# A change to a kernel

A Trainium2 kernel in Tile for eight cores. Each change is traced through the code before it is run; then its result is given, and at the end why.

## The inputs

From the reference program:

~~~python
kernel_name = 'mk_perceiver_d1_seqx_r8_4dff60'
~~~

The reference program's inputs, by name, type and shape, before any split over the cores:

~~~text
x: bfloat16 [64, 64, 128]
ctx_1024: bfloat16 [64, 128, 128]
L0_xattn_Wq: bfloat16 [128, 128]
L0_xattn_bq: bfloat16 [128]
L0_xattn_Wk: bfloat16 [128, 128]
L0_xattn_bk: bfloat16 [128]
L0_xattn_Wv: bfloat16 [128, 128]
L0_xattn_bv: bfloat16 [128]
L0_xattn_Wo: bfloat16 [128, 128]
L0_xattn_bo: bfloat16 [128]
L0_xattn_gamma: bfloat16 [128]
L0_xattn_beta: bfloat16 [128]
L0_attn_Wq: bfloat16 [128, 128]
L0_attn_bq: bfloat16 [128]
L0_attn_Wk: bfloat16 [128, 128]
L0_attn_bk: bfloat16 [128]
L0_attn_Wv: bfloat16 [128, 128]
L0_attn_bv: bfloat16 [128]
L0_attn_Wo: bfloat16 [128, 128]
L0_attn_bo: bfloat16 [128]
L0_ffn_shared_w1: bfloat16 [512, 128]
L0_ffn_shared_w2: bfloat16 [128, 512]
L0_ffn_experts_w1: bfloat16 [8, 512, 128]
L0_ffn_experts_w2: bfloat16 [8, 128, 512]
L0_ffn_gate_w: bfloat16 [8, 128]
~~~

## The kernel

This version passes the check below. Parts that the changes do not touch are left out, as marked.

~~~python
import numpy as np
import ml_dtypes
from contextlib import ExitStack
import concourse.bass as bass
from concourse import mybir
BF = mybir.dt.bfloat16
F32 = mybir.dt.float32
ACT = mybir.ActivationFunctionType
OP = mybir.AluOpType
AX = mybir.AxisListType
def input_shard_spec():
    return {
        "x": (("core_a", "core_b", "hbm"), None, None),
        "ctx_1024": (("core_a", "core_b", "hbm"), None, None),
    }
LAT = {
    ("P", "D"): 190, ("P", "A"): 90, ("P", "P"): 0,
    ("D", "P"): 120, ("D", "A"): 130, ("D", "D"): 60, ("D", "G"): 150,
    ("A", "P"): 90, ("A", "D"): 110, ("A", "A"): 60, ("A", "G"): 150,
    ("G", "A"): 150, ("G", "D"): 150, ("G", "P"): 150, ("G", "G"): 60,
    ("X", "P"): 50, ("X", "A"): 50, ("X", "D"): 50, ("X", "G"): 50,
}
SOFT = 9000
FILL = 0.9
WARM = 5000
class Sched:
    def __init__(self, banks):
        self.ops = []
        self.writer = {}
        self.readers = {}
        self.banks = banks
    def op(self, eng, cost, fn, r="", w="", alloc=None, kind=None, bonus=0, mode=None, tab=None, at=None, alt=None, fix=0):
        r = r.split()
        w = w.split()
        i = len(self.ops)
        o = dict(i=i, eng=eng, cost=cost, fn=fn, r=r, w=w, alloc=alloc, kind=kind, bonus=bonus, mode=mode, tab=tab, at=at, alt=[(eng, cost, fn)] + (alt or []), fix=fix)
        deps = set()
        for n in r:
            if n not in self.writer:
                raise KeyError(n)
            deps |= set(self.writer[n])
        for n in w:
            self.writer.setdefault(n, [])
            if eng != "X" and n in r:
                deps |= set(self.readers.get(n, []))
                self.writer[n] = [i]
            else:
                self.writer[n] = self.writer[n] + [i]
        for n in r:
            if n not in w:
                self.readers.setdefault(n, []).append(i)
        deps.discard(i)
        o["deps"] = deps
        self.ops.append(o)
        return i
    def prepare(self):
        ops = self.ops
        n = len(ops)
        self.succ = succ = [[] for _ in range(n)]
        for o in ops:
            for d in o["deps"]:
                succ[d].append(o["i"])
        self.prio = prio = [0.0] * n
        for o in reversed(ops):
            best = 0
            for s in succ[o["i"]]:
                soft = "lastexp" in o["w"] and "lastexp" in ops[s]["r"]
                o["bonus"] = max(o["bonus"], ops[s]["bonus"] - (SOFT if soft else 0))
                best = max(best, prio[s] + LAT.get((o["eng"], ops[s]["eng"]), 0))
            prio[o["i"]] = best + o["cost"]
        self.users = users = {}
        for o in ops:
            for m in set(o["r"] + o["w"]):
                users.setdefault(m, []).append(o["i"])
        self.alloc_names = {o["alloc"] for o in ops if o["alloc"]}
    def run(self, noise, beta, f=1.0):
# ... lines 77 to 92 left out
        while rdy:
            cands = []
            for i, dep in rdy.items():
# ... lines 96 to 98 left out
                if o["alloc"]:
                    opts = [b for b in self.banks if (self.banks[b] == o["kind"] or (o["kind"] == "ep" and self.banks[b] == "sm")) and owner[b] is None]
                    if not opts:
                        continue
                    bank = min(opts, key=lambda b: (bfree[b], b))
                    tb = max(tb, bfree[bank])
                pick = None
                for k, (e, c, _) in enumerate(o["alt"]):
                    t = tb
                    for pe, pend in dep:
                        t = max(t, pend + LAT.get((pe, e), 0))
                    for m in o["r"]:
                        if m in lastread and lastread[m][0] != e:
                            t = max(t, lastread[m][1] + 60)
                    if e != "X":
                        t = max(t, free[e])
                        if e == "P" and o["mode"] != pmode:
                            t += 100
                    if pick is None or t + c < pick[0] + pick[1]:
                        pick = (t, c, e, k)
                cands.append((pick[0], i, bank, pick[2], pick[3]))
            if not cands:
                return None
            t0, i0, _, eng, k0 = min(cands)
            lim = t0 + ops[i0]["alt"][k0][1]
            t, i, bank, eng, k = max((c for c in cands if c[3] == eng and c[0] <= lim), key=lambda c: (prio[c[1]] - beta * (c[0] - t0), -c[1]))
            o = ops[i]
            del rdy[i]
            cost = o["alt"][k][1]
            start[i] = t
            end[i] = t + cost
            chosen[i] = k
            if eng != "X":
                free[eng] = end[i]
            if eng == "P":
                pmode = o["mode"]
            if o["alloc"]:
                owner[bank] = o["alloc"]
                bankof[o["alloc"]] = bank
            for m in set(o["r"] + o["w"]):
                if m in left:
                    if m in o["r"]:
                        lastread[m] = (eng, end[i])
                    left[m] -= 1
                    if left[m] == 0:
                        b = bankof[m]
                        owner[b] = None
                        bfree[b] = max(end[j] for j in users[m]) + 150
            order.append(i)
            for s in succ[i]:
                ndep[s] -= 1
                if ndep[s] == 0:
                    rdy[s] = [(ops[d]["alt"][chosen[d]][0], end[d]) for d in ops[s]["deps"]]
        if len(order) != n:
            return None
        order.sort(key=lambda i: (start[i], i))
        for i in range(n):
            ops[i]["start"] = start[i]
            ops[i]["bank"] = bankof.get(ops[i]["alloc"])
            ops[i]["eng"], ops[i]["cost"], ops[i]["fn"] = ops[i]["alt"][chosen[i]]
        return max(end), [dict(ops[i]) for i in order]
    def search(self, iters):
        self.prepare()
        n = len(self.ops)
        best = None
        rng = np.random.default_rng(1)
        cur = np.zeros(n)
        grid = [(f, beta) for f in (0.0, 0.1, 0.2, 0.3, 0.4, 0.5, 0.7, 1.0) for beta in (0.0, 0.5, 1.0, 2.0, 4.0)]
        for k in range(iters):
            if k < len(grid):
                nz = np.zeros(n)
                f, beta = grid[k]
            else:
                mask = rng.random(n) < 0.1
                nz, beta = cur + mask * rng.normal(0, 900, n), bb
                f = bf_
            r = self.run(nz, beta, f)
            if r and (best is None or r[0] <= best[0]):
                best = r
                cur, bb, bf_ = nz, beta, f
        print("SEARCH", bb, bf_)
        return best
def kernel(tc, ins, outs):
    nc = tc.nc
    out = outs[0]
    NP = 4
    SC = 8.0 ** -0.5
    SA = 128.0 ** -0.5
    bf = ml_dtypes.bfloat16
    qi = np.arange(128)[:, None]
    ki = np.arange(128)[None, :]
    ident_np = np.eye(128)
    cen_np = np.eye(128) - 1.0 / 128
    cm_np = np.where((qi // 64 == ki // 64) & (ki <= qi), 0.0, -1e30)
    m4_np = (qi % 32) // 8 == np.arange(4)[None, :]
    cst_d = nc.inline_tensor(np.concatenate([ident_np, cen_np, cm_np, m4_np], axis=1).astype(bf), name="cst_tab")
    with ExitStack() as es:
        cp = es.enter_context(tc.tile_pool(name="const", bufs=1))
        pp = es.enter_context(tc.tile_pool(name="psum", bufs=1, space=bass.MemoryType.PSUM))
        tiles = {}
        def T(name, shape=None, dtype=BF):
            if name not in tiles:
                tiles[name] = cp.tile(shape, dtype, name=name)
            return tiles[name]
        P = {}
        banks = {"B0": "big", "B1": "big", "s0": "sm", "s1": "sm", "s2": "sm", "s3": "ep"}
        S = Sched(banks)
        def mm(o, l, r, start=True, stop=True, **k):
            nc.tensor.matmul(o, l, r, start=start, stop=stop, **k)
        V, A, G = nc.vector, nc.scalar, nc.gpsimd
        xs = [T(f"x{h}", [128, 2, 128]) for h in range(2)]
        cst = T("cst", [128, 388])
        ident = cst[:, 0:128]
        cen = cst[:, 128:256]
        cmask = cst[:, 256:384]
        wq, wk, wo = [T(n, [128, 128]) for n in ("wq", "wk", "wo")]
        awq, awk, awv = [T(n, [128, 128]) for n in ("awq", "awk", "awv")]
        browA = T("browA", [2, 128])
        browB = T("browB", [15, 128])
        nc.scalar.preload_act_table_set("natural_log_exp_and_others")
        def arrive(t, name):
            S.op("X", 0, None, w=name, at=t)
        xr = ins["x"][:, :, :].rearrange("(t b) s d -> (b s) t d", b=2)
        ctxT = {h: T("ctxTall", [128, 1024])[:, h * 512 : (h + 1) * 512] for h in range(2)}
        wvT = T("wvT", [128, 128])
        awoT = T("awoT", [128, 128])
        sp_loads = [
            ("x0", xs[0][:], xr[:, 0:2], 2600, False),
            ("ctxT", T("ctxTall")[:], ins["ctx_1024"][:, :, :].rearrange("b s d -> (b s) d"), 4000, True),
            ("x1", xs[1][:], xr[:, 2:4], 4650, False),
# ... lines 229 to 245 left out
        for c in range(4):
            tl.append((f"w2s{c}", T("w2Tall")[:, c, 8], ins["L0_ffn_shared_w2"][:, c * 128 : (c + 1) * 128], 10000 + 500 * c))
        for g in range(2):
            tl.append((f"w1e{g}", T("w1Tall")[:, 4 * g : 4 * g + 4].rearrange("p e h -> p (e h)"), ins["L0_ffn_experts_w1"][4 * g : 4 * g + 4, :, :].rearrange("e h d -> (e h) d"), 14000 + 4000 * g))
            for c in range(4):
                tl.append((f"w2e{g}{c}", T("w2Tall")[:, c, 4 * g : 4 * g + 4].rearrange("p e d -> p (e d)"), ins["L0_ffn_experts_w2"][4 * g : 4 * g + 4, :, c * 128 : (c + 1) * 128].rearrange("e d f -> (e d) f"), 15000 + 4000 * g + 500 * c))
        def row(n):
            return ins[n][:].rearrange("(o d) -> o d", o=1)
        pool_loads = [(browA[0:1, :], row("L0_xattn_bq")), (browA[1:2, :], row("L0_xattn_bk"))]
        for i, n in enumerate(["L0_xattn_bv", "L0_xattn_bo", "L0_attn_bq", "L0_attn_bv", "L0_attn_bo", "L0_xattn_gamma", "L0_xattn_beta"]):
            pool_loads.append((browB[i : i + 1, :], row(n)))
        pool_loads.append((browB[7:15, :], ins["L0_ffn_gate_w"][:, :]))
        for n, t in [(l[0], l[3]) for l in sp_loads + act_loads + tl]:
            arrive(t, n)
        arrive(4000, "browA")
        arrive(7200, "browB")
        eps = T("eps", [128, 1], F32)
        mhalf = T("mhalf", [128, 2], F32)
        m4f = T("m4f", [128, 4], F32)
        colA = T("colA", [128, 2], F32)
        vxm = T("vxm", [128, 8, 16, 9])
        vx = [vxm[:, 4 * h : 4 * h + 4] for h in range(2)]
        zero = T("zero", [128, 512])
        S.op("D", 200, lambda: V.memset(zero[:], 0.0), w="zero", bonus=20000)
        warm = pp.tile([128, 512], F32, name="warm", tag="s3")
        def filler(n):
            while n > 0:
                k = min(n, 4)
                mm(warm[:, 0 : 128 * k], zero[:, 0:128], zero[:, 0 : 128 * k])
                n -= k
        S.op("P", 3400, lambda: filler(32), r="zero", w="warm", mode="f", bonus=20000)
        onec = T("onec", [128, 1])
        def f_memsets():
            V.memset(onec[:], 1.0)
            V.memset(eps[:], 1e-5)
            V.memset(mhalf[:], -0.5)
            for h in range(2):
                V.memset(vx[h][:, :, :, 8:9], 1.0)
        S.op("D", 300, f_memsets, w="eps vxo0 vxo1")
        S.op("D", 65, lambda: V.tensor_copy(m4f[:], cst[:, 384:388]), r="cst", w="m4f")
        def ps_name(n, dtype=F32):
            if "keep" in P:
                P[n] = P["keep"]
                return P[n]
            b = P["@" + n]
            shape = [128, 1024] if (banks[b] == "big" or dtype == BF) else [128, 512]
            P[n] = pp.tile(shape, dtype, name=n, tag=b)
            return P[n]
        def alloc(n, dtype=F32):
            return ps_name(n, dtype)
        HB = 8000
        def bonus(h):
            return HB if h == 0 else 0
        def stats(p, src, mv, key_in, key_out, b):
            st = T(f"st_{key_out}", [128, 6], F32)
            S.op("D", 202, lambda: V.bn_stats(st[:], src), r=key_in, w=f"st_{key_out}", bonus=b)
            S.op("D", 75, lambda: V.bn_aggr(mv, st[:]), r=f"st_{key_out}", w=key_out, bonus=b)
        xwT = {}
        def wtrans(n, src, b):
            def f():
                t = alloc(f"p_{n}T", BF)
                nc.tensor.transpose(t[:, 0:128], src[:], ident)
            S.op("P", 107, f, r=f"{n} cst", w=f"p_{n}T", alloc=f"p_{n}T", kind="sm", mode="f", bonus=b)
            dst = T(f"{n}T", [128, 128])
            S.op("A", 240, lambda: A.copy(dst[:], P[f"p_{n}T"][:, 0:128]), r=f"p_{n}T", w=f"{n}T", bonus=b)
            xwT[n] = dst
        wtrans("wk", wk, HB)
        wtrans("wq", wq, HB)
        def fA():
            t = alloc("p_colA", BF)
            nc.tensor.transpose(t[:, 0:2], browA[:], ident[0:2, 0:2])
        S.op("P", 60, fA, r="browA cst", w="p_colA", alloc="p_colA", kind="sm", mode="k", bonus=HB)
        S.op("D", 65, lambda: V.tensor_copy(colA[:], P["p_colA"][:, 0:2]), r="p_colA", w="colA", bonus=HB)
        kT, xhT, q4 = {}, {}, {}
        kTm = T("kTm", [128, 1024])
        q4m = T("q4m", [128, 4, 512])
        for h in range(2):
            b = bonus(h)
            mv = T(f"mv{h}", [128, 2, 2], F32)
            for i in range(2):
                stats(None, xs[h][:, i, :], mv[:, i, :], f"x{h}", f"mv{h}{i}", b)
            ln = T(f"ln{h}", [128, 2], F32)
            r1 = T(f"rstd{h}", [128, 2], F32)
            S.op("A", 190, lambda h=h, ln=ln, mv=mv: A.activation(ln[:], mv[:, :, 1], ACT.Ln, bias=eps[:, 0:1]), r=f"mv{h}0 mv{h}1 eps", w=f"ln{h}", bonus=b, tab="e")
            S.op("A", 110, lambda h=h, ln=ln, r1=r1: A.activation(r1[:], ln[:], ACT.Exp, scale=-0.5), r=f"ln{h}", w=f"rstd{h}", bonus=b, tab="e")
            xh = T(f"xh{h}", [128, 2, 128])
            for i in range(2):
                S.op("D", 230, lambda i=i, h=h, xh=xh, mv=mv, r1=r1: V.tensor_scalar(xh[:, i, :], xs[h][:, i, :], mv[:, i, 0:1], r1[:, i : i + 1], op0=OP.subtract, op1=OP.mult), r=f"x{h} rstd{h}", w=f"xh{h}{i}", bonus=b,
                     alt=[("G", 763, lambda i=i, h=h, xh=xh, mv=mv, r1=r1: G.tensor_scalar(xh[:, i, :], xs[h][:, i, :], mv[:, i, 0:1], r1[:, i : i + 1], op0=OP.subtract, op1=OP.mult))])
            def fx(h=h, xh=xh):
                t = alloc(f"p_xhT{h}", BF)
                for i in range(2):
                    nc.tensor.transpose(t[:, i * 128 : (i + 1) * 128], xh[:, i, :], ident)
            S.op("P", 214, fx, r=f"xh{h}0 xh{h}1 cst", w=f"p_xhT{h}", alloc=f"p_xhT{h}", kind="sm", mode="f", bonus=b)
            xhT[h] = T(f"xhT{h}", [128, 256])
            S.op("D", 200, lambda h=h: V.tensor_copy(xhT[h][:], P[f"p_xhT{h}"][:, 0:256]), r=f"p_xhT{h}", w=f"xhT{h}", bonus=b,
                 alt=[("A", 265, lambda h=h: A.copy(xhT[h][:], P[f"p_xhT{h}"][:, 0:256]))])
            def fk(h=h):
                t = alloc(f"p_k{h}")
                mm(t[:], xwT["wk"][:], ctxT[h])
            S.op("P", 330, fk, r="wkT ctxT", w=f"p_k{h}", alloc=f"p_k{h}", kind="sm", mode="f", bonus=b)
            kT[h] = kTm[:, 512 * h : 512 * h + 512]
            S.op("A", 571, lambda h=h: A.activation(kT[h][:], P[f"p_k{h}"][:], ACT.Identity, bias=colA[:, 1:2]), r=f"p_k{h} colA", w=f"kT{h}", bonus=b,
                 alt=[("D", 658, lambda h=h: V.tensor_scalar(kT[h][:], P[f"p_k{h}"][:], colA[:, 1:2], None, op0=OP.add))])
            def fq(h=h):
                t = alloc(f"p_q{h}")
                mm(t[:, 0:256], xwT["wq"][:], xhT[h][:])
            S.op("P", 215, fq, r=f"wqT xhT{h}", w=f"p_q{h}", alloc=f"p_q{h}", kind="sm", mode="f", bonus=b)
            q4[h] = q4m[:, :, 256 * h : 256 * h + 256]
            qT = T(f"qT{h}", [128, 256])
            S.op("D", 392, lambda h=h, qT=qT: V.tensor_scalar(qT[:], P[f"p_q{h}"][:, 0:256], colA[:, 0:1], None, op0=OP.add), r=f"p_q{h} colA", w=f"qT{h}", bonus=b)
            for j in range(4):
                S.op("D", 196, lambda h=h, j=j, qT=qT: V.tensor_scalar(q4[h][:, j, :], qT[:], m4f[:, j : j + 1], None, op0=OP.mult), r=f"qT{h} m4f", w=f"q4{h}{j}", bonus=b,
                     alt=[("A", 350, lambda h=h, j=j, qT=qT: A.mul(q4[h][:, j, :], qT[:], m4f[:, j : j + 1]))])
            def fv(h=h):
                t = alloc(f"p_v{h}")
                for i in range(4):
                    mm(t[:, i * 128 : (i + 1) * 128], ctxT[h][:, i * 128 : (i + 1) * 128], wvT[:])
            S.op("P", 428, fv, r="wvT ctxT", w=f"p_v{h}", alloc=f"p_v{h}", kind="sm", mode="f", bonus=b)
            S.op("D", 600, lambda h=h: V.tensor_copy(vx[h][:, :, :, 0:8], P[f"p_v{h}"][:].rearrange("p (b h d) -> p b h d", b=4, h=16)), r=f"p_v{h} vxo{h}", w=f"vx{h}", bonus=b,
                 alt=[("A", 560, lambda h=h: A.copy(vx[h][:, :, :, 0:8], P[f"p_v{h}"][:].rearrange("p (b h d) -> p b h d", b=4, h=16)))])
        colb = T("colb", [128, 15])
        bv = T("bv", [128, 1], F32)
        def fB():
            t = alloc("p_colB", BF)
            nc.tensor.transpose(t[:, 0:15], browB[:], ident[0:15, 0:15])
        S.op("P", 60, fB, r="browB cst", w="p_colB", alloc="p_colB", kind="sm", mode="k")
        S.op("D", 70, lambda: V.tensor_copy(colb[:], P["p_colB"][:, 0:15]), r="p_colB", w="colb")
        S.op("D", 70, lambda: V.tensor_copy(bv[:], P["p_colB"][:, 0:1]), r="p_colB", w="bv")
        def sel(i):
            return ident[0:15, i : i + 1].to_broadcast([15, 128])
        def fgb():
            t = alloc("p_gb")
            mm(t[:, 0:128], sel(5), browB[:])
            mm(t[:, 128:256], sel(6), browB[:])
            mm(t[:, 256:384], sel(4), browB[:])
        S.op("P", 330, fgb, r="browB cst", w="p_gb", alloc="p_gb", kind="sm", mode="k")
        gb = T("gb", [128, 384], F32)
        S.op("A", 430, lambda: A.copy(gb[:], P["p_gb"][:, 0:384]), r="p_gb", w="gb", alt=[("D", 465, lambda: V.tensor_copy(gb[:], P["p_gb"][:, 0:384]))])
        def fwo():
            t = alloc("p_wo")
            mm(t[:, 0:128], wo[:], cen)
            mm(t[:, 128:256], colb[:, 1:2].to_broadcast([128, 128]), cen)
        S.op("P", 214, fwo, r="wo cst colb", w="p_wo", alloc="p_wo", kind="sm", mode="f")
        wob = T("wob", [128, 2, 256])
        S.op("A", 300, lambda: A.copy(wob[:, 0, :], P["p_wo"][:, 0:256]), r="p_wo", w="wobA", alt=[("D", 330, lambda: V.tensor_copy(wob[:, 0, :], P["p_wo"][:, 0:256]))])
# ... lines 392 to 395 left out
            S.op("G", 600, lambda h=h: G.tensor_tensor(xb[h][:], xs[h][:], gb[:, 128:256].unsqueeze(1).to_broadcast([128, 2, 128]), op=OP.add), r=f"x{h} gb", w=f"xb{h}")
        def fm():
            t = alloc("p_m")
            mm(t[:, 0:128], awq[:], awk[:])
            mm(t[:, 128:129], awk[:], colb[:, 2:3])
            mm(t[:, 256:384], awv[:], awoT[:])
            mm(t[:, 384:512], colb[:, 3:4].to_broadcast([128, 128]), awoT[:])
# ... lines 403 to 412 left out
        x1, x2, x3T, lgs, m8 = {}, {}, {}, {}, {}
        def ln_scale(key, src, dst, n, h, b, scale=1.0):
            l = T(f"l_{key}", [128, 2], F32)
            S.op("A", 190, lambda: A.activation(l[:], src, ACT.Ln, scale=scale, bias=eps[:, 0:1]), r=n, w=f"l_{key}", bonus=b, tab="e")
            S.op("A", 100, lambda: A.activation(dst[:], l[:], ACT.Exp, scale=-0.5), r=f"l_{key}", w=f"r_{key}" + (" lastexp" if key == "30" else ""), bonus=b, tab="e")
        def ln_any(key, src, dst, n, h, b, scale=1.0):
            if key != "31":
                return ln_scale(key, src, dst, n, h, b, scale)
            l = T(f"l_{key}", [128, 2], F32)
            S.op("D", 70, lambda: V.tensor_scalar(l[:], src, scale, 1e-5, op0=OP.mult, op1=OP.add), r=n, w=f"l_{key}", bonus=b)
            S.op("G", 505, lambda: G.tensor_tensor(dst[:], l[:], mhalf[:], op=OP.pow), r=f"l_{key} eps", w=f"r_{key}", bonus=b)
        def silu_table():
            S.op("A", 1400, lambda: A.activation(scr[:], eps[:], ACT.Tanh), r="lastexp eps", w="silutab", bonus=HB + 6000, tab="s")
        scr = T("scr", [128, 1], F32)
        def xattn(h):
            b = bonus(h)
            pair = [2 * h, 2 * h + 1]
            for i, p in enumerate(pair):
                bp = b + (400 if i == 0 else 0)
                ex[p] = T(f"ex{p}", [128, 4, 512])
                for gg in range(2):
                    n = f"p_s{p}{gg}"
                    def fs(gg=gg, n=n, h=h, i=i):
                        s = alloc(n)
                        for bb in range(2):
                            for g in range(2):
                                Gr = gg * 2 + g
                                B = 2 * i + bb
                                mm(s[:, g * 512 + bb * 256 : g * 512 + (bb + 1) * 256],
                                   kT[h][32 * Gr : 32 * Gr + 32, B * 128 : (B + 1) * 128],
                                   q4[h][32 * Gr : 32 * Gr + 32, :, B * 64 : (B + 1) * 64],
                                   tile_position=(32 * Gr, 0))
# ... lines 445 to 447 left out
                def fo(p=p, n=n, h=h, i=i):
                    t = alloc(n)
                    o = t[:, 0:144].rearrange("p (h d) -> p h d", h=16)
                    for hd in range(16):
                        for bb in range(2):
                            c0 = bb * 256 + (hd % 4) * 64
                            mm(o[bb * 64 : (bb + 1) * 64, hd, :], ex[p][:, hd // 4, c0 : c0 + 64], vx[h][:, 2 * i + bb, hd, :], tile_position=(0, 64 * bb))
                S.op("P", 910, fo, r=f"ex{p}0 ex{p}1 vx{h}", w=n, alloc=n, kind="sm", mode="c", bonus=bp)
                rc = T("rcall", [128, 64], F32)[:, p * 16 : (p + 1) * 16]
                a = T(f"a{p}", [128, 16, 8])
                def o3(n):
                    return P[n][:, 0:144].rearrange("p (h d) -> p h d", h=16)
                S.op("D", 165, lambda n=n, rc=rc: V.reciprocal(rc, o3(n)[:, :, 8]), r=n, w=f"rc{p}", bonus=bp)
                S.op("D", 202, lambda n=n, rc=rc, a=a: V.tensor_tensor(a[:], o3(n)[:, :, 0:8], rc.unsqueeze(2).to_broadcast([128, 16, 8]), op=OP.mult), r=f"{n} rc{p}", w=f"a{p}", bonus=bp)
        def rest(h):
            b = bonus(h)
            pair = [2 * h, 2 * h + 1]
            def ftr2(name, src):
                def f():
                    t = alloc(name, BF)
                    for i in range(2):
                        nc.tensor.transpose(t[:, i * 128 : (i + 1) * 128], src[i], ident)
                return f
            def evac2(name, dst, key, b):
                S.op("D", 198, lambda: V.tensor_copy(dst[:], P[name][:, 0:256]), r=name, w=key, bonus=b,
                     alt=[("A", 265, lambda: A.copy(dst[:], P[name][:, 0:256]))])
            S.op("P", 215, ftr2(f"p_aT{h}", [T(f"a{p}")[:].rearrange("p h d -> p (h d)") for p in pair]), r=f"a{pair[0]} a{pair[1]}", w=f"p_aT{h}", alloc=f"p_aT{h}", kind="sm", mode="f", bonus=b)
            aT = T(f"aT{h}", [128, 256])
            S.op("D", 265, lambda h=h, aT=aT: V.tensor_scalar(aT[:], P[f"p_aT{h}"][:, 0:256], bv[:, 0:1], None, op0=OP.add), r=f"p_aT{h} bv", w=f"aT{h}", bonus=b,
                 alt=[("A", 358, lambda h=h, aT=aT: A.activation(aT[:], P[f"p_aT{h}"][:, 0:256], ACT.Identity, bias=bv[:, 0:1]))])
            n = f"p_y{h}"
            def fy(n=n, aT=aT):
                t = alloc(n)
                for i in range(2):
                    mm(t[:, i * 256 : (i + 1) * 256], ident, wob[:, :, 128:256], start=True, stop=False)
                    mm(t[:, i * 256 : (i + 1) * 256], aT[:, i * 128 : (i + 1) * 128], wob[:, :, 0:128], start=False, stop=True)
            S.op("P", 850, fy, r=f"aT{h} wobA wobB", w=n, alloc=n, kind="sm", mode="f", bonus=b)
            ss = T(f"ss{h}", [128, 2], F32)
            for i in range(2):
                sq = T(f"sq{h}{i}", [128, 128])
                S.op("A", 290, lambda n=n, sq=sq, ss=ss, i=i: A.activation(sq[:], P[n][:, i * 256 : i * 256 + 128], ACT.Square, accum_out=ss[:, i : i + 1]), r=n, w=f"ss{h}", bonus=b)
            r1 = T(f"r1{h}", [128, 2], F32)
# ... lines 490 to 496 left out
            ln_any(f"2{h}", mv2[:, :, 1], r2, f"mv2{pair[0]} mv2{pair[1]}", h, b)
            def norm(dst, src, mv, rr, i, key, rkeys, b):
                f = lambda e: lambda: e.tensor_scalar(dst[:], src[:], mv[:, i, 0:1], rr[:, i : i + 1], op0=OP.subtract, op1=OP.mult)
                S.op("D", 256, f(V), r=rkeys, w=key, bonus=b)
            xh2 = [T(f"xh2{p}", [128, 128]) for p in pair]
# ... lines 502 to 507 left out
            def fz(n=n, x2T=x2T):
                t = alloc(n)
                mm(t[:, 0:256], mt[:], x2T[:])
            def fvo(n=n, x2T=x2T):
                t = alloc(n.replace("z", "u"))
                for i in range(2):
                    mm(t[:, i * 128 : (i + 1) * 128], x2T[:, i * 128 : (i + 1) * 128], mvo[:])
# ... lines 515 to 523 left out
            def fss(n=n, tT=tT, x2T=x2T):
                t = alloc(n)
                for i in range(2):
                    c = slice(i * 128, (i + 1) * 128)
                    mm(t[:, c], ident, cmask, start=True, stop=False)
                    mm(t[:, c], tT[:, c], x2T[:, c], start=False, stop=True)
            S.op("P", 430, fss, r=f"tT{h} x2T{h}", w=n, alloc=n, kind="sm", mode="f", bonus=b)
            nmx = T(f"nmx{h}", [128, 2], F32)
            S.op("D", 331, lambda n=n, nmx=nmx, h=h: V.tensor_reduce(nmx[:], P[n][:, 0:256].rearrange("p (a b) -> p a b", a=2), AX.X, OP.max, negate=True), r=n, w=f"nmx{h}", bonus=b)
            pr = [T(f"pr{p}", [128, 128]) for p in pair]
            for i, p in enumerate(pair):
# ... lines 535 to 539 left out
            def fy2(n=n, prT=prT, vo=vo):
                t = alloc(n)
                for i in range(2):
                    mm(t[:, i * 129 : (i + 1) * 129], prT[:, i * 128 : (i + 1) * 128], vo[:, i, 0:129])
# ... lines 544 to 560 left out
            n = f"p_lg{h}"
            lgs[h] = T(f"lgs{h}", [128, 2, 8], F32)
            m8[h] = T(f"m8{h}", [128, 2, 8], F32)
            def flg(n=n, h=h):
                t = alloc(n)
                for i in range(2):
                    mm(t[:, i * 8 : (i + 1) * 8], x3T[h][:, i * 128 : (i + 1) * 128], colb[:, 7:15])
            S.op("P", 60, flg, r=f"x3T{h} colb", w=n, alloc=n, kind="sm", mode="f", bonus=b)
            S.op("D", 70, lambda n=n, h=h: V.tensor_copy(lgs[h][:].rearrange("p a b -> p (a b)"), P[n][:, 0:16]), r=n, w=f"lgs{h}", bonus=b)
            for i in range(2):
                S.op("D", 70, lambda h=h, i=i: V.max(m8[h][:, i, :], lgs[h][:, i, :]), r=f"lgs{h}", w=f"m8{h}", bonus=b)
        xattn(0)
        xattn(1)
        okA = T("okA", [128, 64], F32)
        okB = T("okB", [128, 64], F32)
        ok = T("ok", [128, 64])
        okf = T("okf", [1, 1], F32)
        flag = T("flag", [1, 1], mybir.dt.int32)
        allrc = T("rcall")
        S.op("G", 350, lambda: G.tensor_scalar(okA[:], allrc[:], 1e30, None, op0=OP.is_le), r="rc0 rc1 rc2 rc3", w="okA", bonus=HB)
        S.op("G", 350, lambda: G.tensor_scalar(okB[:], allrc[:], 1e-37, None, op0=OP.is_ge), r="rc0 rc1 rc2 rc3", w="okB", bonus=HB)
        S.op("G", 350, lambda: G.tensor_tensor(ok[:], okA[:], okB[:], op=OP.mult), r="okA okB", w="ok", bonus=HB)
        def fok():
            t = alloc("p_ok")
            mm(t[0:1, 0:64], onec[:], ok[:])
        S.op("P", 110, fok, r="ok eps", w="p_ok", alloc="p_ok", kind="sm", mode="k", bonus=HB)
        S.op("D", 90, lambda: V.tensor_reduce(okf[:], P["p_ok"][0:1, 0:64], AX.X, OP.min), r="p_ok", w="okf", bonus=HB)
        S.op("D", 70, lambda: V.tensor_copy(flag[:], okf[:]), r="okf", w="flag", bonus=HB)
        rest(0)
        rest(1)
        silu_table()
        def fallback(done, todo):
            later = {m for q in todo for m in q["r"] + q["w"]}
            kept = {q["alloc"] for q in done if q["alloc"] and q["alloc"] in later}
            keptP = {n: P[n] for n in kept}
            spare = [k for k in banks if k not in {P["@" + n] for n in kept}]
            assert {"B0", "B1", "s3"} <= set(spare)
            def ps(bank, name, dtype=F32):
                wide = dtype == BF or banks[bank] == "big"
                return pp.tile([128, 2048 if dtype == BF and banks[bank] == "big" else 1024 if wide else 512], dtype, name=name, tag=bank)
            aB = T("s_aB", [64, 8, 128])
            mx = T("s_mx", [128, 8], F32)
            e8 = T("s_e8", [128, 8, 128])
            e8T = T("s_e8T", [128, 8, 128])
            rc = T("s_rc", [64, 16], F32)
            qB = T("s_qB", [128, 4, 64])
            kB = T("s_kB", [128, 128])
            vB = T("s_vB", [128, 16, 9])
            with tc.For_i(0, 8) as B:
                V.tensor_copy(qB[:], q4m[:, :, bass.ds(B * 64, 64)])
                V.tensor_copy(kB[:], kTm[:, bass.ds(B * 128, 128)])
                V.tensor_copy(vB[:], vxm[:, bass.ds(B, 1), :, :].rearrange("p a h d -> p (a h) d"))
                sc = ps("B0", "ssc")
                for hd in range(16):
                    Gr, j = hd // 4, hd % 4
                    half, slot = Gr % 2, Gr // 2 * 4 + j
                    mm(sc[64 * half : 64 * half + 64, slot * 128 : (slot + 1) * 128],
                       qB[32 * Gr : 32 * Gr + 32, j, :],
                       kB[32 * Gr : 32 * Gr + 32, :],
                       tile_position=(32 * Gr, 64 * half))
                V.tensor_reduce(mx[:], sc[:].rearrange("p (a b) -> p a b", a=8), AX.X, OP.max, negate=True)
                V.tensor_scalar(mx[:], mx[:], SC, None, op0=OP.mult)
                for q in range(8):
                    A.activation(e8[:, q, :], sc[:, q * 128 : (q + 1) * 128], ACT.Exp, scale=SC, bias=mx[:, q : q + 1])
                et = ps("B1", "set", BF)
                for q in range(8):
                    nc.tensor.transpose(et[:, q * 128 : (q + 1) * 128], e8[:, q, :], ident)
                V.tensor_copy(e8T[:].rearrange("p a b -> p (a b)"), et[:, 0:1024])
                o_ps = ps("s3", "so")
                o = o_ps[0:64, 0:144].rearrange("p (h d) -> p h d", h=16)
                for hd in range(16):
                    half, slot = hd // 4 % 2, hd // 8 * 4 + hd % 4
                    mm(o[:, hd, :], e8T[:, slot, 64 * half : 64 * half + 64], vB[:, hd, :])
                V.reciprocal(rc[:], o[:, :, 8])
                V.tensor_tensor(aB[:, bass.ds(B, 1), :].rearrange("p a (h d) -> p (a h) d", h=16), o[:, :, 0:8], rc[:].unsqueeze(2).to_broadcast([64, 16, 8]), op=OP.mult)
            for B in range(8):
                V.tensor_copy(T(f"a{B // 2}")[64 * (B % 2) : 64 * (B % 2) + 64], aB[:, B, :].rearrange("p (h d) -> p h d", h=16))
            stale = {f"a{p}" for p in range(NP)}
            redo = []
            for q in done:
                if any(m in stale for m in q["r"]) and not any(m in ("a0", "a1", "a2", "a3") for m in q["w"]):
                    redo.append(q)
                    stale |= set(q["w"])
            last = {}
            for k, q in enumerate(redo):
                for m in q["r"] + q["w"]:
                    last[m] = k
            held = {}
            for k, q in enumerate(redo):
# ... lines 650 to 652 left out
                elif n:
                    P["@" + n] = bank = [x for x in spare if x not in held.values()][0]
                    held[n] = bank
                q["fn"]()
                P.pop("keep", None)
                for m in q["r"] + q["w"]:
                    if m in held and last[m] == k:
                        held.pop(m)
            P.update(keptP)
        gt = {}
        for h in range(2):
# ... lines 664 to 674 left out
            S.op("D", 70, lambda th=th, g2=g2: V.tensor_scalar(g2[:], th[:], -0.5, 0.5, op0=OP.mult, op1=OP.add), r=f"th{h}", w=f"g2{h}", bonus=b)
            S.op("D", 75, lambda h=h, ga=ga: V.tensor_tensor(ga[:], lgs[h][:], bc(m8[h][:, :, 0]), op=OP.is_ge), r=rr, w=f"ga{h}", bonus=b)
            S.op("D", 75, lambda h=h, gm=gm: V.tensor_tensor(gm[:], lgs[h][:], bc(m8[h][:, :, 1]), op=OP.is_ge), r=rr, w=f"gm{h}", bonus=b)
            S.op("D", 75, lambda ga=ga, th=th: V.tensor_tensor(ga[:], ga[:], bc(th[:]), op=OP.mult), r=f"ga{h} th{h}", w=f"ga{h}", bonus=b)
            S.op("D", 75, lambda ga=ga, g2=g2: V.tensor_tensor(ga[:], ga[:], bc(g2[:]), op=OP.add), r=f"ga{h} g2{h}", w=f"ga{h}", bonus=b)
# ... lines 680 to 684 left out
        def accumulate(p, e, n, c0, k, b):
            if k == 0:
                S.op("D", 200, lambda: V.tensor_tensor(acc[p][:], P[n][:, c0 : c0 + 128], x2[p][:], op=OP.add), r=f"{n} x2_{p}", w=f"acc{p}", bonus=b)
            else:
                last = k == 8
                dst = mine[p] if last else acc[p][:]
                h, i = p // 2, p % 2
                S.op("D", 263, lambda: V.scalar_tensor_tensor(dst, P[n][:, c0 : c0 + 128], gt[h][:, i, e : e + 1], acc[p][:], op0=OP.mult, op1=OP.add), r=f"{n} gt{h} acc{p}", w=f"mine{p}" if last else f"acc{p}", bonus=b)
        def wkey(e):
            return "w1s" if e == 8 else f"w1e{e // 4}"
        def w2key(e):
            return " ".join(("w2s%d" % c if e == 8 else "w2e%d%d" % (e // 4, c)) for c in range(4))
        for k, e in enumerate(order):
            b = bonus(0) + 3000 - 300 * k
            n = f"p_h0{e}"
            def fh(e=e, n=n):
                t = alloc(n)
                for c in range(4):
                    mm(t[:, c * 256 : (c + 1) * 256], w1T[e][:, c * 128 : (c + 1) * 128], x3T[0][:])
# ... lines 704 to 707 left out
            def fe(e=e, n=n, hs=hs):
                t = alloc(n)
                for i in range(2):
                    for c in range(4):
                        mm(t[:, i * 128 : (i + 1) * 128], hs[:, c, i * 128 : (i + 1) * 128], w2T[e][:, c], start=(c == 0), stop=(c == 3))
# ... lines 713 to 715 left out
        for p in (2, 3):
            for g, es in enumerate([[8, 0], [1, 2], [3, 4], [5, 6], [7]]):
                b = bonus(1) + 3000 - 300 * g - 3000 * (p - 2)
                n = f"p_h{p}_{g}"
                ne = len(es)
                def fh(n=n, es=es, p=p):
                    t = alloc(n)
                    for q, e in enumerate(es):
                        for c in range(4):
                            mm(t[:, q * 512 + c * 128 : q * 512 + (c + 1) * 128], w1T[e][:, c * 128 : (c + 1) * 128], x3T[1][:, (p - 2) * 128 : (p - 1) * 128])
                S.op("P", 265 * ne, fh, r=" ".join(sorted({wkey(e) for e in es})) + " x3T1", w=n, alloc=n, kind="big", mode="f", bonus=b, fix=-4000 * (p - 2))
                hs = T(f"hs{p}_{g}", [128, ne, 4, 128])
                S.op("A", 904 if ne == 2 else 478, lambda n=n, hs=hs, ne=ne: A.activation(hs[:].rearrange("p a b c -> p (a b c)"), P[n][:, 0 : 512 * ne], ACT.Silu), r=f"{n} silutab", w=f"hs{p}_{g}", bonus=b, tab="s", fix=-4000 * (p - 2))
                n = f"p_e{p}_{g}"
                def fe(es=es, n=n, hs=hs):
                    t = alloc(n)
                    for q, e in enumerate(es):
                        for c in range(4):
                            mm(t[:, q * 128 : (q + 1) * 128], hs[:, q, c, :], w2T[e][:, c], start=(c == 0), stop=(c == 3))
# ... lines 735 to 737 left out
        o_r = out[:, :, :].rearrange("(r t b) s d -> (b s) r t d", r=8, b=2)
        def fsend(src, every, stores):
            with tc.collective(replica_groups=[list(range(8))], shared_outs=[every[:]], sems=1) as cc:
                (recv,) = cc.sems
                cc.remote_dma_broadcast_einops(every[:], src, remote_sem=recv, repeat="R p f -> S p R f")
                cc.wait_inc(recv, 16, acquire=[every[:]])
            for dst, sl in stores:
                nc.sync.dma_start(out=dst, in_=every[:, :, sl])
# ... lines 746 to 748 left out
            S.op("G", 2500, lambda p=p: fsend(mine[p], T(f"every{p}", [128, 8, 128]), [(o_r[:, :, p, :], sl[0])]), r=f"mine{p}", w=f"sent{p}")
        import time
        _t = time.time()
        mk, plan = S.search(200)
        busy = {}
        for o in plan:
            busy[o["eng"]] = busy.get(o["eng"], 0) + o["cost"]
        tc_dbg = (mk, busy, time.time() - _t)
        print("PLAN", tc_dbg)
        with tc.manual_schedule():
            for _, dst, src, _ in act_loads:
                nc.scalar.dma_start(out=dst, in_=src)
            for _, dst, src, _, tr in sp_loads:
                nc.sync.dma_start(out=dst, in_=src, transpose=tr)
            for _, dst, src, _ in tl:
                nc.sync.dma_start(out=dst, in_=src, transpose=True)
            for dst, src in pool_loads:
                nc.gpsimd.dma_start(out=dst, in_=src)
            moe0 = min(o["start"] for o in plan if o["w"][0].startswith("p_h"))
            t_pe = None
            guarded = False
            for o in plan:
                if not guarded and o["start"] >= moe0 and o["fn"] is not None:
                    guarded = True
                    good = nc.values_load(flag[0:1, 0:1], min_val=0, max_val=128)
                    with tc.If(good >= 0):
                        fallback([q for q in plan if q["fn"] is not None and q["start"] < moe0], [q for q in plan if q["fn"] is not None and q["start"] >= moe0])
                if o["fn"] is None:
                    continue
                if o["alloc"]:
                    P["@" + o["alloc"]] = o["bank"]
                if o["eng"] == "P" and t_pe is not None and moe0 - WARM < o["start"] < moe0:
                    nfill = int((o["start"] - t_pe - 120) * FILL / 107)
                    if nfill > 0:
                        filler(min(nfill, 24))
                if o["eng"] == "P":
                    t_pe = o["start"] + o["cost"]
                o["fn"]()
~~~

## The check

Each version is built for the chip and then run in the instruction-level simulator with its race detector on. The run must end, and the outputs must be finite and agree with the reference within bounds. A version can fail by a data race, a semaphore race, a deadlock, NaN or inf, wrong values, a read of memory that it has not written, or a refusal by the build. The simulator fills memory that was never written with NaN and refuses most reads of bytes that still belong to an earlier tile. Tile gives a tile its slot at its first write; tiles of one tag take their slots in the order in which the code first writes them, while other ready work may be reordered; a deadlock over slots is found when the kernel is built.

## Change 1, to the kernel above

~~~diff
--- before.py
+++ after.py
@@ -21,8 +21,9 @@
     ("X", "P"): 50, ("X", "A"): 50, ("X", "D"): 50, ("X", "G"): 50,
 }
 SOFT = 9000
-FILL = 0.9
-WARM = 5000
+FILL = 0.85
+WINDOW = 3413
+TARGET = 4500
 class Sched:
     def __init__(self, banks):
         self.ops = []
@@ -33,6 +34,8 @@
         r = r.split()
         w = w.split()
         i = len(self.ops)
+        if eng == "P" and cost != 3401 and not w[0].startswith(("p_h", "p_e")):
+            cost = cost * 0.64
         o = dict(i=i, eng=eng, cost=cost, fn=fn, r=r, w=w, alloc=alloc, kind=kind, bonus=bonus, mode=mode, tab=tab, at=at, alt=[(eng, cost, fn)] + (alt or []), fix=fix)
         deps = set()
         for n in r:
@@ -203,8 +206,15 @@
         P = {}
         banks = {"B0": "big", "B1": "big", "s0": "sm", "s1": "sm", "s2": "sm", "s3": "ep"}
         S = Sched(banks)
+        cols = [0.0]
+        def count(o, l):
+            cols[0] += int(np.prod(o.shape[1:])) * l.shape[0] / 128
         def mm(o, l, r, start=True, stop=True, **k):
+            count(o, l)
             nc.tensor.matmul(o, l, r, start=start, stop=stop, **k)
+        def pt(o, i, idn):
+            count(o, i)
+            nc.tensor.transpose(o, i, idn)
         V, A, G = nc.vector, nc.scalar, nc.gpsimd
         xs = [T(f"x{h}", [128, 2, 128]) for h in range(2)]
         cst = T("cst", [128, 388])
@@ -273,7 +283,7 @@
                 k = min(n, 4)
                 mm(warm[:, 0 : 128 * k], zero[:, 0:128], zero[:, 0 : 128 * k])
                 n -= k
-        S.op("P", 3400, lambda: filler(32), r="zero", w="warm", mode="f", bonus=20000)
+        S.op("P", 3401, lambda: filler(32), r="zero", w="warm", mode="f", bonus=20000)
         onec = T("onec", [128, 1])
         def f_memsets():
             V.memset(onec[:], 1.0)
@@ -304,7 +314,7 @@
         def wtrans(n, src, b):
             def f():
                 t = alloc(f"p_{n}T", BF)
-                nc.tensor.transpose(t[:, 0:128], src[:], ident)
+                pt(t[:, 0:128], src[:], ident)
             S.op("P", 107, f, r=f"{n} cst", w=f"p_{n}T", alloc=f"p_{n}T", kind="sm", mode="f", bonus=b)
             dst = T(f"{n}T", [128, 128])
             S.op("A", 240, lambda: A.copy(dst[:], P[f"p_{n}T"][:, 0:128]), r=f"p_{n}T", w=f"{n}T", bonus=b)
@@ -313,7 +323,7 @@
         wtrans("wq", wq, HB)
         def fA():
             t = alloc("p_colA", BF)
-            nc.tensor.transpose(t[:, 0:2], browA[:], ident[0:2, 0:2])
+            pt(t[:, 0:2], browA[:], ident[0:2, 0:2])
         S.op("P", 60, fA, r="browA cst", w="p_colA", alloc="p_colA", kind="sm", mode="k", bonus=HB)
         S.op("D", 65, lambda: V.tensor_copy(colA[:], P["p_colA"][:, 0:2]), r="p_colA", w="colA", bonus=HB)
         kT, xhT, q4 = {}, {}, {}
@@ -335,7 +345,7 @@
             def fx(h=h, xh=xh):
                 t = alloc(f"p_xhT{h}", BF)
                 for i in range(2):
-                    nc.tensor.transpose(t[:, i * 128 : (i + 1) * 128], xh[:, i, :], ident)
+                    pt(t[:, i * 128 : (i + 1) * 128], xh[:, i, :], ident)
             S.op("P", 214, fx, r=f"xh{h}0 xh{h}1 cst", w=f"p_xhT{h}", alloc=f"p_xhT{h}", kind="sm", mode="f", bonus=b)
             xhT[h] = T(f"xhT{h}", [128, 256])
             S.op("D", 200, lambda h=h: V.tensor_copy(xhT[h][:], P[f"p_xhT{h}"][:, 0:256]), r=f"p_xhT{h}", w=f"xhT{h}", bonus=b,
@@ -368,7 +378,7 @@
         bv = T("bv", [128, 1], F32)
         def fB():
             t = alloc("p_colB", BF)
-            nc.tensor.transpose(t[:, 0:15], browB[:], ident[0:15, 0:15])
+            pt(t[:, 0:15], browB[:], ident[0:15, 0:15])
         S.op("P", 60, fB, r="browB cst", w="p_colB", alloc="p_colB", kind="sm", mode="k")
         S.op("D", 70, lambda: V.tensor_copy(colb[:], P["p_colB"][:, 0:15]), r="p_colB", w="colb")
         S.op("D", 70, lambda: V.tensor_copy(bv[:], P["p_colB"][:, 0:1]), r="p_colB", w="bv")
@@ -466,7 +476,7 @@
                 def f():
                     t = alloc(name, BF)
                     for i in range(2):
-                        nc.tensor.transpose(t[:, i * 128 : (i + 1) * 128], src[i], ident)
+                        pt(t[:, i * 128 : (i + 1) * 128], src[i], ident)
                 return f
             def evac2(name, dst, key, b):
                 S.op("D", 198, lambda: V.tensor_copy(dst[:], P[name][:, 0:256]), r=name, w=key, bonus=b,
@@ -578,7 +588,7 @@
         flag = T("flag", [1, 1], mybir.dt.int32)
         allrc = T("rcall")
         S.op("G", 350, lambda: G.tensor_scalar(okA[:], allrc[:], 1e30, None, op0=OP.is_le), r="rc0 rc1 rc2 rc3", w="okA", bonus=HB)
-        S.op("G", 350, lambda: G.tensor_scalar(okB[:], allrc[:], 1e-37, None, op0=OP.is_ge), r="rc0 rc1 rc2 rc3", w="okB", bonus=HB)
+        S.op("G", 350, lambda: G.tensor_scalar(okB[:], allrc[:], 1e-30, None, op0=OP.is_ge), r="rc0 rc1 rc2 rc3", w="okB", bonus=HB)
         S.op("G", 350, lambda: G.tensor_tensor(ok[:], okA[:], okB[:], op=OP.mult), r="okA okB", w="ok", bonus=HB)
         def fok():
             t = alloc("p_ok")
@@ -624,7 +634,7 @@
                     A.activation(e8[:, q, :], sc[:, q * 128 : (q + 1) * 128], ACT.Exp, scale=SC, bias=mx[:, q : q + 1])
                 et = ps("B1", "set", BF)
                 for q in range(8):
-                    nc.tensor.transpose(et[:, q * 128 : (q + 1) * 128], e8[:, q, :], ident)
+                    pt(et[:, q * 128 : (q + 1) * 128], e8[:, q, :], ident)
                 V.tensor_copy(e8T[:].rearrange("p a b -> p (a b)"), et[:, 0:1024])
                 o_ps = ps("s3", "so")
                 o = o_ps[0:64, 0:144].rearrange("p (h d) -> p h d", h=16)
@@ -766,21 +776,32 @@
                 nc.gpsimd.dma_start(out=dst, in_=src)
             moe0 = min(o["start"] for o in plan if o["w"][0].startswith("p_h"))
             t_pe = None
+            hist = []
+            def top_up(now):
+                if t_pe is None:
+                    return 0
+                have = sum(n for t, n in hist if t > now - WINDOW)
+                if now < 24000: print("TOP %.2f gap %.2f have %d"%(now/1000,(now-t_pe)/1000,have))
+                k = int(max(0, min((now - t_pe - 60) * FILL / 66, (TARGET - have) / 128 + 1)))
+                filler(k)
+                return k
             guarded = False
             for o in plan:
                 if not guarded and o["start"] >= moe0 and o["fn"] is not None:
                     guarded = True
+                    top_up(moe0)
                     good = nc.values_load(flag[0:1, 0:1], min_val=0, max_val=128)
-                    with tc.If(good >= 0):
+                    with tc.If(good < 128):
                         fallback([q for q in plan if q["fn"] is not None and q["start"] < moe0], [q for q in plan if q["fn"] is not None and q["start"] >= moe0])
                 if o["fn"] is None:
                     continue
                 if o["alloc"]:
                     P["@" + o["alloc"]] = o["bank"]
-                if o["eng"] == "P" and t_pe is not None and moe0 - WARM < o["start"] < moe0:
-                    nfill = int((o["start"] - t_pe - 120) * FILL / 107)
-                    if nfill > 0:
-                        filler(min(nfill, 24))
                 if o["eng"] == "P":
+                    nfill = 0 if guarded else top_up(o["start"])
                     t_pe = o["start"] + o["cost"]
+                    cols[0] = 0.0
+                    o["fn"]()
+                    hist.append((t_pe, cols[0] + 128 * nfill))
+                    continue
                 o["fn"]()
~~~

### Trace

1. Hunks in order.
 - Constants: `FILL` becomes 0.85, `WARM` goes, `WINDOW` and `TARGET` arrive.
 - `Sched.op`: scales a "P" cost by 0.64 unless it is 3401 or writes `p_h*`/`p_e*`.
 - `count`, `cols` and `pt`: `mm` counts columns; `pt` wraps the transpose.
 - The warm op's cost becomes 3401.
 - Five main-path transposes become `pt`, and one in `fallback` does too.
 - The `okB` threshold goes from 1e-37 to 1e-30.
 - The emission loop: `top_up` and `hist`, fillers from the first PE op up to the guard, and `good >= 0` becomes `good < 128`.

2. `Sched.op`. `w = w.split()` precedes `w[0]`, and every printed "P" op writes at least one name, so the index exists. The new cost is assigned before `o = dict(...)` and before `alt=[(eng, cost, fn)]`, so both carry the same number. Example: `wtrans` 107 becomes 68.48; the `fy` op 850 becomes 544; `p_h2_0` stays at 530. The warm op keeps 3401, matching the string of the test. Costs are floats only in the planner.

3. Can changed costs produce an order with a slot deadlock? `order.sort(key=lambda i: (start[i], i))` emits by planned start. A bank is reassigned only when `owner[b] is None`, and `tb = max(tb, bfree[bank])` puts the new start after `max(end[j] for j in users[m]) + 150`. So each user of the old tile starts earlier than the new tile's first writer and is emitted earlier, whatever the costs. The invariant does not use the old numbers.

4. `count`. For `fk`, `o = t[:]` is [128,512] (tag s*), `l` is [128,128]: 512·128/128 = 512. For `fA`, `o` is [128,2] and `l` is `browA[:]` with 2 rows: 2·2/128. For `fo`, `o[bb*64:..., hd, :]` has trailing shape (9,). For `sel(5)`, `l.shape[0]` is 15. In `fallback`, slices in `pt` and `mm` use Python integers, so the loop register does not reach a shape. All arguments are access patterns, including `src[i]` in `ftr2`, which is a rearranged slice. `pt` passes the same three operands on to `nc.tensor.transpose`, so legality is unaltered.

5. Which bank does a filler write, and could another tile own it? `warm` has tag "s3". A planner bank qualifies if `self.banks[b] == o["kind"]` or if the kind is "ep" and the bank "sm". s3 is declared "ep", so a "sm" or "big" allocation never gets it. The expert outputs `p_e*` depend on `p_h*`, so they start after `moe0`. The other claimant is `ps("s3", "so")` in `fallback`. The last filler is `top_up(moe0)`, issued before `values_load` and the `If`; afterwards `nfill = 0 if guarded else ...` calls none. `warm` is therefore never touched after s3 changes hands, even though fillers now run much earlier than the old 5000 ns window.

6. Does the first filler read `zero` before it is written? At the first PE op `t_pe is None`, so `top_up` returns 0. The warm op reads `zero`, whose memset carries bonus 20000 and precedes it by the dependency. Later `top_up` calls need some PE op already emitted; even if that were not the warm op, input arrivals are at thousands of ns and the memset is free to start at 0. Closed.

7. Filler counts by hand. First PE op: 0, and `hist` gets 32·128 = 4096 columns. A next op with a gap of 600 ns within the window: `have` 4096, min(540·0.85/66 = 6.9, 404/128+1 = 4.2) gives 4, one `mm` of 512 columns, which is a full bank of `warm`. A gap of 40 ns gives a negative value, clipped to 0, and `filler(0)` does nothing. Largest k is 4500/128+1, that is 36, in chunks of at most 4. At the guard the same formula applies. Fillers sit between ops, and each op closes its accumulation groups; the Trainium skill's PSUM page says `first_mm` clears bits only in the bank being written, so a filler in s3 leaves another bank's groups alone. `cols[0] = 0.0` comes after `top_up`, so fillers are counted once through `128 * nfill`. `top_up` reads `t_pe` from the enclosing function and never assigns it.

8. The guard. `ok` is 0 or 1; `mm(t[0:1, 0:64], onec[:], ok[:])` sums 128 partitions, so a good column is exactly 128, and the minimum is 128. `good < 128` is then false, and it stays within `max_val=128`. Previously the body always ran. Is anything after the guard written only there? The body rewrites `a0`..`a3`, which `xattn` already wrote, and redoes ops from `done`, which also ran before. `s_*` tiles stay inside. `P.update(keptP)` restores every PSUM name that `todo` uses, so later reads address tiles written before the branch. Lines 650 to 652 (the kept-tile branch) are left out.

9. Do the main-path values equal the fallback's? Main: `kT[32*Gr..]` against `q4[..., :, B*64..]` fills columns g*512+bb*256+j*64; `fo` reads `ex[p][:, hd // 4, c0]` with c0 = bb*256+(hd%4)*64, against `vx[h][:, 2*i+bb, hd, :]`. For hd 0, 7 and 15 this is Gr 0, 1, 3 and j 0, 3, 3, as in `fallback`. Division by column 8 normalises both. The exponential lines are left out. The missing maximum matters only for extreme sums, which the flag catches; 1e-30 merely triggers earlier.

10. Is `flag` written before `values_load`? The `ok` chain has bonus 8000, propagated back to `rc3`; it is three GpSimd ops, one matmul and two short copies, against the long `rest(0)` chain up to `x3T0`. Cheaper PE ops shorten both. `assert {"B0","B1","s3"} <= set(spare)`: score tiles feed `ex`, needed by `rc`, hence finished by then; s3 is free by step 5. These are schedule estimates rather than a strict dependency, and they leave some room for doubt.

11. Weighing. No new access lacks an owner or an order. The riskiest is the early filler write to `warm`, closed by the planner's kind test, which keeps s3 away from "sm", and by `0 if guarded`. Remaining doubt is the skipped branch and the re-planned order. A pass is expected.

Verdict before the run: it passes the check (chance of passing: 82 in 100).

### Result

The version passed the check.

## Why change 1 passed

A near version deadlocked:

~~~text
concourse.bass_interp.DeadlockException: Deadlock detected!
Tile so_826 (needed by I-765, BassTileConditionalBlock from kernel.py::785) is waiting for a slot of tag 's3' of pool 'psum' (bufs=1); all of that tag's slots are held by warm_123.
If the tiles on a line above must be live at the same time, raise bufs= for their tag or give some of them another tag.
Core 0, ins I-967, InstMatmult from kernel.py::214 deadlocked waiting for instruction I-765, BassTileConditionalBlock from kernel.py::785 to start in instruction I-967
Core 0, ins I-969, InstMatmult from kernel.py::214 deadlocked waiting for instruction I-965, InstTensorCopy from kernel.py::482 to complete in instruction I-969
[cut]
~~~

From that version to this one:

~~~diff
--- before.py
+++ after.py
@@ -24,5 +24,5 @@
 FILL = 0.85
 WINDOW = 3413
-TARGET = 3500
+TARGET = 4500
 class Sched:
     def __init__(self, banks):
@@ -777,9 +777,18 @@
             moe0 = min(o["start"] for o in plan if o["w"][0].startswith("p_h"))
             t_pe = None
-            hist, nfill = [], 0
+            hist = []
+            def top_up(now):
+                if t_pe is None:
+                    return 0
+                have = sum(n for t, n in hist if t > now - WINDOW)
+                if now < 24000: print("TOP %.2f gap %.2f have %d"%(now/1000,(now-t_pe)/1000,have))
+                k = int(max(0, min((now - t_pe - 60) * FILL / 66, (TARGET - have) / 128 + 1)))
+                filler(k)
+                return k
             guarded = False
             for o in plan:
                 if not guarded and o["start"] >= moe0 and o["fn"] is not None:
                     guarded = True
+                    top_up(moe0)
                     good = nc.values_load(flag[0:1, 0:1], min_val=0, max_val=128)
                     with tc.If(good < 128):
@@ -790,14 +799,9 @@
                     P["@" + o["alloc"]] = o["bank"]
                 if o["eng"] == "P":
-                    if t_pe is not None and o["start"] <= moe0:
-                        have = sum(n for t, n in hist if t > o["start"] - WINDOW)
-                        room = (o["start"] - t_pe - 60) * FILL / 66
-                        nfill = int(min(room, (TARGET - have) / 128 + 1))
-                        if nfill > 0:
-                            filler(nfill)
+                    nfill = 0 if guarded else top_up(o["start"])
                     t_pe = o["start"] + o["cost"]
                     cols[0] = 0.0
                     o["fn"]()
-                    hist.append((t_pe, cols[0] + 128 * max(0, nfill)))
+                    hist.append((t_pe, cols[0] + 128 * nfill))
                     continue
                 o["fn"]()
~~~

The weak point is tag `s3`. The pool has `bufs=1`; `warm` takes the slot early, and `so` inside `fallback` needs it in the conditional block. All filler writes to `warm` must therefore be emitted before the `If`. The passing version ensures this with `top_up(moe0)` ahead of `values_load` and `nfill = 0 if guarded else top_up(o["start"])` afterwards.

The near version tested `o["start"] <= moe0` instead. `moe0` is the minimum start of the `p_h` ops, so the op that starts exactly there passes both `o["start"] >= moe0`, which emits the fallback, and `<= moe0`, which emits fillers after it. The message agrees: `so_826`, needed by I-765, the `BassTileConditionalBlock`, waits for a slot held by `warm_123`, and I-967, an `InstMatmult` from `mm`, waits for I-765 to start. I-967 is likely that filler, though the message does not name its tile. `warm` cannot be released before its last writer, which stands behind the block that wants its slot.

The rule behind this is Tile's: a tile's release depends on every instruction that accesses the tile. The message shows the outcome, the slot still held by `warm`. With `guarded` in the condition, equality at `moe0` cannot matter.

On a chip. No chip run of this version is shown, and a pass in the simulator leaves that open.

The trace in hindsight. The forecast was right, and step 5 decided it: it found `so` as the claimant of s3 and quoted `nfill = 0 if guarded else ...`. Step 10 is false at "one matmul and two short copies": after the matmul come one `V.tensor_reduce` and one `V.tensor_copy`. Step 2 is false at "Costs are floats only in the planner": the emission loop also reads `o["cost"]` into `t_pe`, which `top_up` uses, and only `int(...)` there makes the filler count whole. Step 7's "fillers are counted once" does not hold for the guard's `top_up(moe0)`, whose return value is dropped; no later `top_up` reads `hist`, so nothing depends on it. Step 5 omits that redone ops may also draw s3 from `spare`; they too lie inside the `If`, so the same line covers them. Step 5 never sees which allocations have kind "ep", since those lines are left out. Step 8 leaned on the unseen kept-tile branch, and step 9 on the unseen exponential lines. The run settles step 10's doubt about `spare` and the re-planned order for this plan; it does not show that the fallback arm itself was taken.

To carry over. When filler work is moved around a conditional whose body claims the filler tile's only slot, check that the boundary op itself, the one starting exactly at the threshold, emits no filler after the conditional; compare `<=` against `>=` at equality.
